# A change to a kernel

A Trainium2 kernel in raw Bass. Each change is traced through the code before it is run; then its result is given, and at the end why.

## The inputs

From the reference program:

~~~python
kernel_name = 'mk_conv_attn_hybrid_d4_conv_nchw256_r4_ad93f4'
~~~

The reference program's inputs, by name, type and shape:

~~~text
x: float32 [8, 64, 16, 16]
L0_conv_w_qkv: float32 [192, 64, 1, 1]
L0_conv_w_dw: float32 [192, 1, 5, 5]
L0_conv_w_pw: float32 [192, 8, 1, 1]
L0_conv_w_proj: float32 [64, 128, 1, 1]
L0_conv_bn_gamma: float32 [64]
L0_conv_bn_beta: float32 [64]
L0_conv_bn_mean: float32 [64]
L0_conv_bn_var: float32 [64]
L1_conv_weight: float32 [64, 64, 3, 3]
L2_attn_Wcq: float32 [64, 24]
L2_attn_q_norm_w: float32 [24]
L2_attn_Wq_nope: float32 [24, 512]
L2_attn_Wq_rope: float32 [24, 256]
L2_attn_Wckv: float32 [64, 32]
L2_attn_kv_norm_w: float32 [32]
L2_attn_Wk_nope: float32 [32, 512]
L2_attn_Wv: float32 [32, 512]
L2_attn_Wk_rope: float32 [64, 16]
L2_attn_W_imp: float32 [64, 1]
L2_attn_Wsel_k: float32 [64, 768]
L2_attn_Wsel_v: float32 [64, 512]
L2_attn_Wwin_k: float32 [64, 768]
L2_attn_Wwin_v: float32 [64, 512]
L2_attn_Wgate: float32 [64, 3]
L2_attn_Wproj: float32 [512, 64]
L2_ffn_router_w: float32 [8, 64]
L2_ffn_w1: float32 [8, 64, 64]
L2_ffn_b1: float32 [8, 64]
L2_ffn_w2: float32 [8, 64, 64]
L2_ffn_b2: float32 [8, 64]
L3_attn_w_qkv: float32 [64, 384]
L3_attn_w_out: float32 [128, 64]
L3_attn_b_out: float32 [64]
L3_ffn_Wr: float32 [64, 8]
L3_ffn_br: float32 [8]
L3_ffn_W1: float32 [8, 64, 128]
L3_ffn_b1: float32 [8, 128]
L3_ffn_W2: float32 [8, 128, 64]
L3_ffn_b2: float32 [8, 64]
L3_ffn_gamma: float32 [64]
L3_ffn_beta: float32 [64]
~~~

## The kernel

This version passes the check below. Parts that the changes do not touch are left out, as marked.

~~~python
from contextlib import ExitStack
import numpy as np
import concourse.bass as bass
from concourse import mybir
ALU = mybir.AluOpType
ACT = mybir.ActivationFunctionType
AX = mybir.AxisListType
F32 = mybir.dt.float32
BF16 = mybir.dt.bfloat16
P = 128
B, C, H, W = 8, 64, 16, 16
T = H * W
NT = T // P
PITCH = 20
HEADS, NOPE, ROPE, VDIM = 16, 32, 16, 32
CQ, CKV = 24, 32
HD = NOPE + ROPE
KEEP, WINDOW = 128, 32
NEG = -1.0e9
E, DE = 8, 64
# ... lines 21 to 42 left out
    at, out = 0, {}
# ... lines 44 to 47 left out
def build(nc, x_in, prep_in, early_in, late_in, masks_in, final_in, y_out):
    ctx = ExitStack()
    with ctx:
        def sb(name, shape, dt=F32):
            return ctx.enter_context(nc.sbuf_tensor(name, shape, dt))
        sems = {}
        def S(name):
            if name not in sems:
                sems[name] = ctx.enter_context(nc.semaphore("s_" + name))
            return sems[name]
# ... lines 58 to 61 left out
        late = sb("late", [P, ln])
# ... lines 63 to 66 left out
        kwT = sb("kwT", [P, HEADS, T])
        prep = pr[:, 1, :, :].rearrange("p a n -> p (a n)")[:, 0:pn]
        masks32 = kwT[:, :, :].rearrange("p h t -> p (h t)")[:, 0:mn]
        final = kwT[:, :, :].rearrange("p h t -> p (h t)")[:, 0:fn]
        def cst(name):
            for table, tile in ((eo, early), (lo, late), (mo, masks), (po, prep), (fo, final)):
                if name in table:
                    a, n = table[name]
                    return tile[:, a:a + n]
        ident, identb = cst("ident"), cst("identb")
# ... lines 77 to 81 left out
        f1 = cst("f1").rearrange("p (e m) -> p e m", e=E)
        f2 = cst("f2").rearrange("p (e m) -> p e m", e=E)
# ... lines 84 to 95 left out
        half = sb("half", [P, 1])
# ... lines 97 to 104 stand in the diff
        mv2 = sb("mv2", [P, 2, 2])
        gv2 = sb("gv2", [P, 2])
        mv = sb("mv", [P, 2, 2])
# ... lines 108 to 121 stand in the diff
        xnT = sb("xnT", [P, T])
# ... lines 123 to 126 left out
        cn = sb("cn", [P, NT, 64])
        cnT = sb("cnT", [P, T])
        gl = sb("gl", [P, BR])
        gs = sb("gs", [P, 8])
        gate = sb("gate", [P, BR])
        all_gates = sb("all_gates", [P, B, BR])
        k1n = sb("k1n", [P, T])
        k1h = sb("k1h", [P, T])
        cnH = sb("cnH", [P, T])
        xnH = sb("xnH", [P, T])
        selH = sb("selH", [P, KEEP])
        xp = sb("xp", [P, NT, C])
        xpT = sb("xpT", [P, T])
# ... lines 140 to 145 left out
        selT = sb("selT", [P, KEEP])
        k1T = sb("k1T", [P, T])
        qT = sb("qT", [P, HEADS, T])
        ksT = sb("ksT", [P, HEADS, KEEP])
        k1b = sb("k1b", [P, T], BF16)
        qb = sb("qb", [P, 2, 2, T], BF16)
        kwb = sb("kwb", [P, 2, 2, T], BF16)
        ksb = sb("ksb", [P, 2, 2, KEEP], BF16)
        v1 = sb("v1", [P, NT, HEADS * VDIM])
        vw = sb("vw", [P, NT, HEADS * VDIM])
        vs = sb("vs", [P, HEADS * VDIM])
        mx = sb("mx", [P, NT, HB])
        mh = sb("mh", [P, NT, P], BF16)
# ... lines 159 to 167 left out
        c8 = sb("c8", [P, NT, 8])
# ... lines 169 to 183 left out
        x4 = sb("x4", [P, NT, C])
        x4T = sb("x4T", [P, T])
        all_t4 = sb("all_t4", [P, B, NT, C])
        all_x4 = sb("all_x4", [P, B, NT, C])
        xbar = sb("xbar", [P, B])
        lr = sb("lr", [P, E])
        rw = sb("rw", [P, E])
        rt = sb("rt", [P, 12])
        load = sb("load", [P, E])
        r8 = sb("r8", [P, E, E])
        r8b = sb("r8b", [P, E, E])
# ... lines 195 to 207 stand in the diff
        PV = bank("pv")
        heads = [bank("heads0"), bank("heads1")]
        SA, SB_, SC = bank("side_a"), bank("side_b"), bank("side_c")
        def window(i, dy, dx):
            return img[i][:, dy:dy + H, dx:dx + W]
        PAIRS = HEADS // 2
        PAIR_UNITS = 7
        VALUES = [("v1", 0), ("v1", 1), ("vw", 0), ("vw", 1), ("vs", 0)]
        UNITS = PAIR_UNITS * PAIRS + len(VALUES) + 1
        MAX_OUT = {"max0": (0, HEADS, 2, P), "max1": (HB, HEADS, 1, T), "max2": (2 * HEADS, 2 * HEADS, 2, P),
                   "max3": (HB + 2 * HEADS, HEADS, 1, BAND)}
        MAX_PARTS = {"max0": [(0, 0, 0, 0, P), (0, 1, 2 * P, 0, P)], "max1": [(1, 0, 0, 0, T)],
# ... lines 220 to 234 stand in the diff
                value = (kind, k) in VALUES
                unit_plan.append((r_, HEAD_UNITS + unit_at if value else unit_at - len(VALUES), kind, k))
                unit_at += 1
        unit_plan = [[u[1:] for u in unit_plan if u[0] == r_] for r_ in range(ROUNDS)]
        assert unit_at == UNITS
        def starts(image, n):
            return n >= 0 or type(image) is not int or image > 0
        block = ctx.enter_context(nc.Block())
        def run(eng, step):
# ... lines 244 to 248 left out
            step(None, B - 1, B - 2, B - 3)
            step(None, None, B - 1, B - 2)
            step(None, None, None, B - 1)
# ... lines 252 to 275 stand in the diff
            sp.dma_start(early[:, :], early_in).then_inc(S("early"), 16)
            sp.dma_start(late[:, :], late_in).then_inc(S("late"), 16)
            sp.dma_start(masks32, masks_in).then_inc(S("masks"), 16)
            with sp.Fori(0, B) as b:
                sp.wait_ge(S("x_free"), b + 1)
                for half_ in range(2):
# ... lines 282 to 291 stand in the diff
            pool.wait_ge(S("half"), 1)
# ... lines 293 to 313 left out
            def back(n, image):
                yield from idle(4)
                for t in range(NT):
                    pool.wait_ge(S("y_biased"), image * NT + t + 1)
                    nc.gpsimd.tensor_tensor(yb[:, t, :, :], yb[:, t, :, :],
                                            comb[:, t, :].unsqueeze(2).broadcast_to((P, E, C)), ALU.mult)\
                        .then_inc(S("y_weighted"), 1)
                yield
# ... lines 322 to 328 stand in the diff
                def side():
                    if fresh is not None:
                        yield from front(fresh + 1)
                    elif prev is not None:
                        yield from idle(OUT_ROUND + 1)
                    if prev is not None:
                        yield from back(prev + 1, prev)
                def add_branches(of, g):
                    pool.wait_ge(S("branch_out"), of * 12 + 3 * g + 3)
                    if g == 0 and starts(of, -1):
                        pool.wait_ge(S("attn_out"), of)
                    nc.gpsimd.tensor_tensor(oT[:, g, :], ob[:, g % 2, 0, :], ob[:, g % 2, 1, :], ALU.add)\
                        .then_inc(S("pool_add"), 1)
                    pool.wait_ge(S("pool_add"), of * 4 + g + 1)
# ... lines 343 to 356 stand in the diff
        @block.tensor
        def _(pe):
            wide = [ring[0], ring[1], heads[0], heads[1]]
# ... lines 360 to 371 left out
            pe.wait_ge(S("late"), 16)
# ... lines 373 to 483 left out
            def back(n, image):
# ... lines 485 to 513 left out
                pe.matmul(SA[:, 0:T], cst("q3"), xpT[:, :], start=True, stop=True)
                for t in range(NT):
# ... lines 516 to 522 stand in the diff
                    m = pe.matmul(SA[:, 0:P], kvf[:, t, P:2 * P], kvf[:, t, 0:P], start=(t == 0),
# ... lines 524 to 539 left out
                m.then_inc(S("token_mean"), 1)
                yield
            def step(fresh, nxt, image, prev):
                def side():
                    if fresh is not None:
                        yield from front(fresh + 1)
                    elif prev is not None:
                        yield from idle(OUT_ROUND + 1)
                    if prev is not None:
                        yield from back(prev + 1, prev)
                def units(of, u, kind, k):
                    dst = heads[u % 2]
                    if u >= 2 or starts(of, -1):
                        pe.wait_ge(S("unit_free"), of * UNITS + u - 1)
                    if kind == "q":
                        if k == 0:
                            pe.wait_ge(S("handed"), of * 5 + 5)
                        for i in range(2):
                            m = pe.matmul(dst[:, i * T:(i + 1) * T], w_q[:, 2 * k + i, :], cnH[:, :],
                                          start=True, stop=True)
                    elif kind == "kw":
# ... lines 561 to 567 left out
                    elif kind == "turn":
                        after(of + 1, "mh_ready")
                        pe.sem_inc(S("pe_gap"), 1)
# ... lines 571 to 573 left out
                    elif kind[0] == "v":
                        src = {"v1": cnH, "vw": xnH, "vs": selH}[kind]
                        m = pe.matmul(dst[:, :], src[:, k * P:(k + 1) * P], cst("w_v1" if kind == "v1" else "w_v"),
                                      start=True, stop=True)
                    else:
                        if kind == "max0":
                            pe.wait_ge(S("heads_bf16"), of * 3 * PAIRS + 3 * k + 3)
# ... lines 581 to 589 stand in the diff
                                                  start=False, stop=True)
                                elif br == 2:
                                    m = pe.matmul(out, identb, cst("band_s" if qt == 0 else "band_s1"),
                                                  start=False, stop=True)
                    m.then_inc(S("unit_full"), 1)
                def fold(out, br, h, q_, nq, stop):
                    r = br * HEADS + h
                    return pe.matmul(out, pick[:, r:r + 1].broadcast_to((P, P)), mT[:, q_:q_ + nq],
                                     start=False, stop=stop)
# ... lines 599 to 604 stand in the diff
                    if t >= 2 or starts(image, -1):
# ... lines 606 to 666 left out
                def main(r):
                    if r < SCORE_UNITS:
                        scores(r)
# ... lines 670 to 716 stand in the diff
                for name in names:
                    act.wait_ge(S(name), n)
            def front(n, image):
# ... lines 720 to 727 left out
                act.activation(vtok[:, :, C:P], kv_tok(SA, C), ACT.Copy).then_inc(S("kv_ready"), 1)
# ... lines 729 to 732 left out
                act.activation(xnT[0:C, :], SA[0:C, 0:T], ACT.Copy).then_inc(S("xnT1"), 1)
# ... lines 734 to 755 left out
            def back(n, image):
                yield
                after(n, "xn2_turned")
                act.activation(xpT[0:C, :], SB_[0:C, 0:T], ACT.Copy).then_inc(S("xnT2"), 1)
                yield
                after(n, "logit_max")
                for t in range(NT):
                    act.activation(pe8[:, t, :], SA[:, t * E:(t + 1) * E], ACT.Exp, bias=c8[:, t, 1:2],
                                   accum_out=c8[:, t, 2:3]).then_inc(S("logit_exp"), 1)
                yield
                for u in range(2):
                    act.wait_ge(S("hidden"), image * 2 + u + 1)
                    for i in range(2):
                        a = act.activation(hm[:, 2 * u + i, :], (SC, SB_)[u][:, i * T:(i + 1) * T], ACT.Gelu,
                                           bias=cst("b1")[:, 2 * u + i:2 * u + i + 1])
                a.then_inc(S("gelu1"), 1)
                yield from idle(4)
                after(n, "xn3_turned")
                act.activation(xpT[0:C, :], SB_[0:C, 0:T], ACT.Copy).then_inc(S("xnT3"), 1)
# ... lines 775 to 781 stand in the diff
                act.wait_ge(S("xbar_kept"), n)
                act.sem_inc(S("sc_free"), 1)
                yield
            def step(fresh, nxt, image, prev):
                def side():
                    if fresh is not None:
                        yield from front(fresh + 1, fresh)
                    elif prev is not None:
                        yield from idle(OUT_ROUND + 1)
                    if prev is not None:
                        yield from back(prev + 1, prev)
                def units(of, u, kind, k):
                    if kind in ("q", "kw", "ks"):
                        i = ("q", "kw", "ks").index(kind)
                        src, dst = ((qT, qb), (kwT, kwb), (ksT, ksb))[i]
# ... lines 797 to 805 stand in the diff
                        act.wait_ge(S("unit_free"), of * UNITS + u)
                        if kind == "turn":
                            if image is not None:
                                act.wait_ge(S("scores"), image * SCORE_UNITS + SCORE_UNITS)
                            act.activation(mT[:, :], heads[u % 2][:, 0:P].bitcast(BF16), ACT.Copy)\
# ... lines 811 to 816 stand in the diff
                            dst = {"v1": v1[:, k, :], "vw": vw[:, k, :], "vs": vs[:, :]}[kind]
                            act.activation(dst, heads[u % 2][:, :], ACT.Copy).then_inc(S("unit_free"), 1)
                def main(r):
                    if r == 0:
                        act.wait_ge(S("handed"), image * 5 + 5)
                        if starts(image, -1):
                            act.wait_ge(S("scores"), image * SCORE_UNITS)
                        act.activation(k1T[:, :], k1h[:, :], ACT.Copy).then_inc(S("k1T_taken"), 1)
                    if r < SCORE_UNITS:
                        hp, i = r // 4, r % 4
                        g = hp // 2
                        if hp % 2 == 0 and i == 0 and (g >= 2 or starts(image, -1)):
                            act.wait_ge(S("weighed"), image * 12 + 3 * (g - 1))
                        w = 2 * BAND if i == 3 else 512
# ... lines 831 to 863 stand in the diff
            count = [0]
            def link(ins):
                count[0] += 1
                ins.then_inc(S("dve_chain"), 1)
                dve.wait_ge(S("dve_chain"), count[0])
# ... lines 869 to 875 stand in the diff
            link(V.memset(vtok[:, :, P:P + 1], 1.0))
            dve.sem_inc(S("x_free"), 1)
            dve.wait_ge(S("prep"), 16)
            dve.wait_ge(S("early"), 16)
            V.tensor_tensor(scaled[:, :, :], cst("wi_kv").unsqueeze(1).broadcast_to((P, 26, C)),
                            dw_kv.unsqueeze(2).broadcast_to((P, 26, C)), ALU.mult).then_inc(S("scaled"), 1)
# ... lines 882 to 888 left out
            V.tensor_scalar(bnc[:, 0:1], bn[:, 3:4], 1e-5, None, ALU.add).then_inc(S("bn_var"), 1)
# ... lines 890 to 909 left out
            def tok(src):
                return src[:, 0:NT * C].rearrange("p (t c) -> p t c", t=NT)
# ... lines 912 to 936 left out
            def layer_stats(t, st_, mv_, which):
                for i in range(NT):
                    a = V.bn_stats(st_[:, i, :], t[:, i, :])
                link(a)
                for i in range(NT):
                    a = V.bn_aggr(mv_[:, i, :], st_[:, i, :])
                link(a)
                V.tensor_scalar(mv_[:, :, 1], mv_[:, :, 1], 1e-5, None, ALU.add).then_inc(S(f"ln{which}_var"), 1)
            def layer_apply(n, t, mv_, gv_, out, which):
                after(n, f"ln{which}_rstd")
                for i in range(NT):
                    a = V.tensor_scalar(out[:, i, :], t[:, i, :], mv_[:, i, 0:1], gv_[:, i:i + 1],
                                        ALU.subtract, ALU.mult)
                if which < 5:
                    a.then_inc(S(f"xn{which}"), 1)
                else:
                    link(a)
            def front(n, image):
                dve.wait_ge(S("x_loaded"), image * 32 + 32)
                group_stats(xin, 1)
# ... lines 957 to 962 stand in the diff
# ... lines 963 to 965 left out
                V.tensor_copy(kv1[:, :], SA[:, 0:T]).then_inc(S("kv1_copied"), 1)
# ... lines 967 to 976 left out
                V.tensor_tensor(o0[:, :], SA[:, 0:T], rec0[:, :], ALU.mult).then_inc(S("o0_ready"), 1)
# ... lines 978 to 1044 left out
                V.tensor_copy(k1n[32:64, :], cnT[32:64, :]).then_inc(S("k1n"), 1)
# ... lines 1046 to 1058 left out
            def back(n, image):
# ... lines 1060 to 1111 left out
                link(V.tensor_tensor(kq, k3, k3, ALU.mult))
# ... lines 1113 to 1119 stand in the diff
                V.tensor_tensor(kq, k3, bc(2), ALU.mult).then_inc(S("kv3_normed"), 1)
# ... lines 1121 to 1137 left out
            def step(fresh, nxt, image, prev):
                restart()
                def side():
                    if fresh is not None:
                        yield from front(fresh + 1, fresh)
                    elif prev is not None:
                        yield from idle(OUT_ROUND + 1)
                    if prev is not None:
                        yield from back(prev + 1, prev)
                def units(of, u, kind, k):
                    mx_flat = mx[:, :, :].rearrange("p t c -> p (t c)")
# ... lines 1149 to 1158 stand in the diff
                        dve.sem_inc(S("heads_ready"), 1)
                    elif kind in MAX_PARTS:
                        dve.wait_ge(S("unit_full"), of * UNITS + u + 1)
                        first, apart, parts, keys = MAX_OUT[kind]
                        a = V.tensor_reduce(mx_flat[:, first:first + parts * apart]
                                            .rearrange("p (a b) -> p a b", a=parts)[:, :, 2 * k:2 * k + 2],
# ... lines 1165 to 1171 stand in the diff
                                                   in1=mh[:, :, 0:HB], op0=ALU.mult, op1=ALU.subtract)\
                                .then_inc(S("mh_ready"), 1)
                def branch(of, u):
                    g, br = u // 3, u % 3
                    dve.wait_ge(S("weighed"), of * 12 + u + 1)
                    if br == 0 and (g >= 2 or starts(of, -1)):
                        dve.wait_ge(S("o_summed"), of * 4 + g - 1)
                    link(V.reciprocal(rden[:, :], PV[:, T:2 * T]))
                    V.scalar_tensor_tensor(out=ob[:, g % 2, br, :], in0=PV[:, 0:T], scalar=gate[:, br:br + 1],
# ... lines 1181 to 1188 stand in the diff
                    if r == OUT_ROUND:
                        if starts(image, -1):
                            dve.wait_ge(S("branch_out"), image * 12)
# ... lines 1192 to 1204 stand in the diff
            link(V.tensor_reduce(rt[R, 0:1], lr[R, :], AX.X, ALU.max))
            V.tensor_scalar(rt[R, 1:2], rt[R, 0:1], -1.0, None, ALU.mult).then_inc(S("route_max"), 1)
            dve.wait_ge(S("route_exp"), 1)
            link(V.reciprocal(rt[R, 3:4], rt[R, 2:3]))
            V.tensor_scalar(rw[R, :], rw[R, :], rt[R, 3:4], None, ALU.mult).then_inc(S("route1"), 1)
            dve.wait_ge(S("route_load"), 1)
# ... lines 1211 to 1217 left out
            V.tensor_scalar(rt[R, 5:6], rt[R, 4:5], -1.0, None, ALU.mult).then_inc(S("route_max"), 1)
            dve.wait_ge(S("route_exp"), 2)
# ... lines 1220 to 1230 left out
            V.tensor_scalar(rt[R, 9:10], rt[R, 8:9], -1.0, None, ALU.mult).then_inc(S("route_max"), 1)
            dve.wait_ge(S("route_exp"), 3)
            link(V.tensor_tensor(rw[R, :], rw[R, :], load[R, :], ALU.mult))
            link(V.tensor_reduce(rt[R, 10:11], rw[R, :], AX.X, ALU.add))
            link(V.reciprocal(rt[R, 11:12], rt[R, 10:11]))
            link(V.tensor_scalar(rw[R, :], rw[R, :], rt[R, 11:12], float(T), ALU.mult, ALU.mult))
# ... lines 1237 to 1263 stand in the diff
    k = {}
    k["ident"] = (i == j).astype(f)
# ... lines 1266 to 1270 left out
    key = np.arange(T)[None, :]
# ... lines 1272 to 1295 left out
    at = 0
# ... lines 1297 to 1307 left out
    order = np.arange(192).reshape(8, 3, 8).transpose(1, 0, 2).reshape(192)
# ... lines 1309 to 1384 left out
def kernel(**inputs):
# ... lines 1386 to 1390 left out
    args = [nc.dram_tensor("in_" + k, v.shape, mybir.dt.from_np(v.dtype), kind="ExternalInput").ap()
            for k, v in arrays.items()]
    args.append(nc.dram_tensor("y", (B, C, T), F32, kind="ExternalOutput").ap())
# ... lines 1394 to 1396 left out
~~~

## The check

Each version is built for the chip and then run in the instruction-level simulator with its race detector on. The run must end, and the outputs must be finite and agree with the reference within bounds. A version can fail by a data race, a semaphore race, a deadlock, NaN or inf, wrong values, a read of memory that it has not written, or a refusal by the build. The simulator fills memory that was never written with NaN and refuses most reads of bytes that still belong to an earlier tile.

## Change 1, to the kernel above

~~~diff
--- before.py
+++ after.py
@@ -97,8 +97,9 @@
         onesk = sb("onesk", [P, 32])
         meank = sb("meank", [P, P])
         xin = sb("xin", [P, T])
-        xs = sb("xs", [P, T])
-        xg = sb("xg", [P, T])
+        keep5 = sb("keep5", [P, 5, T])
+        xs, xg, kv1, q0, o0 = [keep5[:, i, :] for i in range(5)]
+        kept = [keep5[:, 0:2, :], keep5[:, 2:4, :], keep5[:, 4, :].rearrange("p (h t) -> p h t", h=2)]
         img = [sb(f"img{i}", [P, PITCH, PITCH]) for i in range(2)]
         st = sb("st", [P, 2, 6])
         st2 = sb("st2", [P, 2, 6])
@@ -108,14 +109,11 @@
         gm = sb("gm", [P, 2])
         gv = sb("gv", [P, 2])
         gt = sb("gt", [P, 2])
-        kv1 = sb("kv1", [P, T])
-        q0 = sb("q0", [P, T])
         ktok = sb("ktok", [P, NT, P])
         vtok = sb("vtok", [P, NT, P + 1])
         kvm = sb("kvm", [P, P])
         ksm = sb("ksm", [P, P])
         den0, rec0 = xg, kv1
-        o0 = sb("o0", [P, T])
         x1 = sb("x1", [P, T])
         t1n = sb("t1n", [P, NT, C])
         xn = sb("xn", [P, NT, C])
@@ -195,13 +193,14 @@
         wd = sb("wd", [P, B, E])
         wdiag = sb("wdiag", [P, B, E])
         ksf = ksT[:, :, :].rearrange("p h t -> p (h t)")
-        x4c = ksf[:, 0:T]
-        w2s = ksf[:, T:T + E * C].rearrange("p (e c) -> p e c", e=E)
-        fb2s = sb("fb2s", [P, C])
-        hf = qT[:, 0:E, :]
+        x4c = [ksf[:, i * T:(i + 1) * T] for i in range(2)]
+        w2s = [ksf[:, 2 * T + i * E * C:2 * T + (i + 1) * E * C].rearrange("p (e c) -> p e c", e=E) for i in range(2)]
+        fb2s = [sb(f"fb2s{i}", [P, C]) for i in range(2)]
+        hf = [qT[:, i * E:(i + 1) * E, :] for i in range(2)]
+        x4s = [x4, xp]
         obf = ob[:, :, :, :].rearrange("p g r t -> p (g r t)")
-        yf, yo, tf = [obf[:, i * NT * C:(i + 1) * NT * C].rearrange("p (t c) -> p t c", t=NT) for i in range(3)]
-        yc = obf[0:C, 3 * NT * C:3 * NT * C + T]
+        yf, yo, *tf = [obf[:, i * NT * C:(i + 1) * NT * C].rearrange("p (t c) -> p t c", t=NT) for i in range(4)]
+        yc = [obf[0:C, 4 * NT * C + i * T:4 * NT * C + (i + 1) * T] for i in range(2)]
         def bank(name):
             return ctx.enter_context(nc.psum_tensor(name, [P, 512], F32))
         ring = [bank("ring0"), bank("ring1")]
@@ -220,15 +219,23 @@
                      "max2": [(0, 2, 0, 0, P), (1, 1, 2 * P, 0, P)], "max3": [(1, 2, 0, T - BAND, BAND)]}
         SCORE_UNITS = 4 * PAIRS
         WEIGH_AT = {8 * g + 8 + d: 3 * g + i for g in range(4) for i, d in enumerate((1, 4, 7))}
-        LATE_ROUND, OUT_ROUND = 2, 4
+        OUT_ROUND = 4
         ROUNDS = 37
+        SIDE_STAGES = (1, 1, 1, 1, 1, 1, 1, 1, 1, 1, 1, 1, 1, 1, 1, 1, 1, 1, 1, 1, 1, 1, 1, 1, 1, 1, 1, 1, 1, 1, 0, 0, 1, 1, 1, 1, 1)
+        PE_ORDER, DVE_ORDER, ACT_ORDER, POOL_ORDER = 'aus', 'aus', 'aus', 'as'
         HEAD_UNITS = UNITS - len(VALUES)
-        at_round = {r: [VALUES[v] for v in vs_] for r, vs_ in enumerate(((0,), (1,), (4,), (2, 3)))}
-        for k in range(PAIRS):
-            for d, kinds in enumerate((("q", "kw"), ("ks",), (), ("max0", "max1"), ("max2", "max3"))):
-                r_ = 4 * k + 4 + d if k < PAIRS - 1 else (32, 33, 33, 34, 35)[d]
-                at_round.setdefault(r_, []).extend((kind, k) for kind in kinds)
-        at_round[36] = [("turn", 0)]
+        at_round = {}
+        for r_, value in zip((0, 1, 3, 3, 2), VALUES):
+            at_round.setdefault(r_, []).append(value)
+        HEADS_AT = (4, 8, 12, 16, 20, 24, 28, 26)
+        HEADS_AFTER = dict(q=0, kw=0, ks=0, max0=2, max1=2, max2=3, max3=3)
+        KEPT = PAIRS - 1
+        PAIR_ORDER = sorted(range(PAIRS), key=lambda k: HEADS_AT[k])
+        slot = {k: i % 2 for i, k in enumerate(PAIR_ORDER)}
+        for k in PAIR_ORDER:
+            for kind, d in HEADS_AFTER.items():
+                at_round.setdefault(HEADS_AT[k] + d, []).append((kind, k))
+        at_round.setdefault(33, []).append(("turn", 0))
         unit_plan, unit_at = [], 0
         for r_ in range(ROUNDS):
             for kind, k in at_round.get(r_, []):
@@ -252,24 +259,33 @@
         def idle(n):
             for _ in range(n):
                 yield
-        def rounds(main, late, units, nxt, image, prev, side, units_first=()):
-            def attention(r):
-                if late and prev is not None:
-                    late(r)
-                if main and image is not None:
-                    main(r)
+        def rounds(order, main, late, units, nxt, image, prev, side):
             for r in range(ROUNDS):
-                if r not in units_first:
-                    attention(r)
-                for u, kind, k in unit_plan[r]:
-                    of = image if kind in ("v1", "vw", "vs") else nxt
-                    if units and of is not None:
-                        units(of, u, kind, k)
-                if r in units_first:
-                    attention(r)
-                next(side, None)
+                for part in order:
+                    if part == "a" and late and prev is not None:
+                        late(r)
+                    if part == "a" and main and image is not None:
+                        main(r)
+                    if part == "u" and units:
+                        for u, kind, k in unit_plan[r]:
+                            of = image if kind in ("v1", "vw", "vs") else nxt
+                            if of is not None:
+                                units(of, u, kind, k)
+                    if part == "s":
+                        for _ in range(SIDE_STAGES[r]):
+                            next(side, None)
             for _ in side:
                 pass
+        def second_loop(eng, turn):
+            for b in (-1, 0, 1):
+                turn(b, b % 2)
+            with eng.Fori(1, B // 2 - 1) as i:
+                for parity in range(2):
+                    turn(eng.snap(2 * i + parity), parity)
+            for b in (B - 2, B - 1, B, B + 1):
+                turn(b, b % 2)
+        def there(image):
+            return type(image) is not int or 0 <= image < B
         @block.sync
         def _(sp):
             sp.dma_start(prep, prep_in).then_inc(S("prep"), 16)
@@ -282,10 +298,12 @@
                     sp.dma_start(xin[half_ * C:(half_ + 1) * C, :], x_in[b]).then_inc(S("x_loaded"), 16)
             sp.wait_ge(S("attention_done"), 1)
             sp.dma_start(final, final_in).then_inc(S("final"), 16)
-            with sp.Fori(0, B) as b:
-                sp.wait_ge(S("y_copied"), b + 1)
-                sp.dma_start(y_out[b], yc[:, :]).then_inc(S("y_stored"), 16)
-            sp.wait_ge(S("y_stored"), 16 * (B + 1))
+            with sp.Fori(0, B // 2) as i:
+                for parity in range(2):
+                    sp.wait_ge(S("y_copied"), 2 * i + parity + 1)
+                    sp.dma_start(y_out[2 * i + parity], yc[parity]).then_inc(S(f"y_stored{parity}"), 16)
+            for parity in range(2):
+                sp.wait_ge(S(f"y_stored{parity}"), 16 * (B // 2))
         @block.gpsimd
         def _(pool):
             nc.gpsimd.memset(half[:, :], -0.5).then_inc(S("half"), 1)
@@ -322,7 +340,7 @@
                 rsqrt(n, gv2[:, :], mv2[:, :, 1], "ln3_var", "ln3_rstd")
                 yield from idle(3)
                 rsqrt(n, n3[:, 2, :], n3[:, 1, :], "n3_var", "n3_rstd")
-                yield from idle(6)
+                yield from idle(4)
                 rsqrt(n, gv2[:, :], mv2[:, :, 1], "ln4_var", "ln4_rstd")
                 yield
             def step(fresh, nxt, image, prev):
@@ -343,14 +361,14 @@
                     nc.gpsimd.tensor_tensor(oT[:, g, :], oT[:, g, :], ob[:, g % 2, 2, :], ALU.add)\
                         .then_inc(S("o_summed"), 1)
                 def late(r):
-                    if r == LATE_ROUND:
+                    if WEIGH_AT.get(r + ROUNDS) == 11:
                         add_branches(prev, 3)
                     if r == OUT_ROUND:
                         back_first(prev + 1)
                 def main(r):
                     if WEIGH_AT.get(r, 0) % 3 == 2:
                         add_branches(image, WEIGH_AT[r] // 3)
-                rounds(main, late, None, nxt, image, prev, side())
+                rounds(POOL_ORDER, main, late, None, nxt, image, prev, side())
             run(pool, step)
             with pool.Fori(0, B) as b:
                 rsqrt(b + 1, gv[:, :], mv[:, :, 1], "ln5_var", "ln5_rstd")
@@ -516,7 +534,7 @@
                     m = pe.matmul(SB_[:, t * T:(t + 1) * T], xpT[:, t * P:(t + 1) * P], cst("kv3"),
                                   start=True, stop=True)
                 m.then_inc(S("qkv3"), 1)
-                yield from idle(4)
+                yield from idle(2)
                 after(n, "kv3_normed", "q3_copied")
                 kvf = kvq[:, :, :, :].rearrange("p t g d -> p t (g d)")
                 for t in range(NT):
@@ -581,9 +599,9 @@
                         for qt, br, at, key0, keys in MAX_PARTS[kind]:
                             for i in range(2):
                                 out = dst[:, at + i * keys:at + (i + 1) * keys]
-                                rhs = (k1b[:, key0:key0 + keys], ksb[:, k % 2, i, :],
-                                       kwb[:, k % 2, i, key0:key0 + keys])[br]
-                                m = pe.matmul(out, qb[:, k % 2, i, qt * P:(qt + 1) * P], rhs,
+                                rhs = (k1b[:, key0:key0 + keys], ksb[:, slot[k], i, :],
+                                       kwb[:, slot[k], i, key0:key0 + keys])[br]
+                                m = pe.matmul(out, qb[:, slot[k], i, qt * P:(qt + 1) * P], rhs,
                                               start=True, stop=(br == 1))
                                 if br == 0:
                                     m = pe.matmul(out[:, keys - P:keys], identb, cst("causal_s"),
@@ -599,6 +617,8 @@
                 def scores(t):
                     hp, i = t // 4, t % 4
                     h0 = 2 * hp
+                    if hp == KEPT and i == 0:
+                        pe.wait_ge(S("moved"), image * 3 + 3)
                     dst = ring[t % 2]
                     if t == 0:
                         after(image + 1, "mT", "k1T_taken")
@@ -670,47 +690,68 @@
                     if r in WEIGH_AT:
                         weigh(image, WEIGH_AT[r])
                 def late(r):
-                    if r == LATE_ROUND:
-                        weigh(prev, 11)
+                    if r + ROUNDS in WEIGH_AT:
+                        weigh(prev, WEIGH_AT[r + ROUNDS])
                     if r == OUT_ROUND:
                         back_first(prev + 1, prev)
-                rounds(main, late, units, nxt, image, prev, side(), units_first=(0,))
+                rounds(PE_ORDER, main, late, units, nxt, image, prev, side())
             run(pe, step)
-            pe.wait_ge(S("final"), 16)
-            pe.wait_ge(S("xbar_kept"), B)
-            pe.matmul(SB_[0:B, 0:E], xbar[:, :], cst("r3"), start=True, stop=True).then_inc(S("route_logits"), 1)
-            pe.wait_ge(S("route1"), 1)
-            pe.matmul(SB_[0:B, 16:16 + E], meank[0:B, 0:B], rw[0:B, :], start=True, stop=True)\
-                .then_inc(S("route_load"), 1)
-            pe.wait_ge(S("route2"), 1)
-            pe.matmul(SA[:, 0:B * E], meank[:, :], wdiag[:, :, :].rearrange("p b e -> p (b e)"),
-                      start=True, stop=True).then_inc(S("route_bc"), 1)
-            with pe.Fori(0, B) as b:
-                n = pe.snap(b + 1)
-                pe.wait_ge(S("x4_fetched"), n)
+            def turn_in(b, parity):
+                pe.wait_ge(S("x4_fetched"), b + 1)
                 pe.sem_inc(S("pe_gap"), 1)
                 for t in range(NT):
-                    m = pe.transpose(SA[0:C, T + t * P:T + (t + 1) * P], x4[:, t, :], ident)
+                    m = pe.transpose(SA[0:C, t * P:(t + 1) * P], x4s[parity][:, t, :], ident)
                 m.then_inc(S("x4_turned"), 1)
-                pe.wait_ge(S("x4c"), n)
-                pe.wait_ge(S("f_in"), n)
+            def hidden(b, parity):
+                pe.wait_ge(S("x4c"), b + 1)
                 for e in range(E):
-                    m = pe.matmul(wide[e // 2][:, (e % 2) * T:(e % 2 + 1) * T], f1[:, e, :], x4c[:, :],
+                    if e % 2 == 0 and (type(b) is not int or b > 0):
+                        pe.wait_ge(S("f_gelu"), b * E - E + e + 2)
+                    m = pe.matmul(wide[e // 2][:, (e % 2) * T:(e % 2 + 1) * T], f1[:, e, :], x4c[parity][:, :],
                                   start=True, stop=True)
                     if e % 2:
                         m.then_inc(S("f_hidden"), 1)
+            def experts(b, parity):
+                pe.wait_ge(S("f_in"), b + 1)
                 pe.wait_ge(S("f_gelu"), b * E + E)
+                if type(b) is not int or b > 0:
+                    pe.wait_ge(S("f_read"), b)
                 for t in range(NT):
                     for e in range(E):
-                        m = pe.matmul(SB_[:, t * C:(t + 1) * C], hf[:, e, t * P:(t + 1) * P], w2s[:, e, :],
-                                      start=(e == 0), stop=False)
-                    m = pe.matmul(SB_[:, t * C:(t + 1) * C], meank[:, :], fb2s[:, :], start=False, stop=True)
+                        m = pe.matmul(SB_[:, t * C:(t + 1) * C], hf[parity][:, e, t * P:(t + 1) * P],
+                                      w2s[parity][:, e, :], start=(e == 0), stop=False)
+                    m = pe.matmul(SB_[:, t * C:(t + 1) * C], meank[:, :], fb2s[parity][:, :], start=False, stop=True)
                 m.then_inc(S("f_out"), 1)
-                pe.wait_ge(S("tf_ready"), n)
+            def turn_out(b, parity):
+                pe.wait_ge(S("tf_ready"), b + 1)
+                if type(b) is not int or b > 0:
+                    pe.wait_ge(S("y_copied"), b)
                 pe.sem_inc(S("pe_gap"), 1)
                 for t in range(NT):
-                    m = pe.transpose(SA[0:C, t * P:(t + 1) * P], tf[:, t, :], ident)
+                    m = pe.transpose(SC[0:C, t * P:(t + 1) * P], tf[parity][:, t, :], ident)
                 m.then_inc(S("f_turned"), 1)
+            def route():
+                pe.wait_ge(S("xbar_kept"), B)
+                pe.matmul(SB_[0:B, 0:E], xbar[:, :], cst("r3"), start=True, stop=True).then_inc(S("route_logits"), 1)
+                pe.wait_ge(S("route1"), 1)
+                pe.matmul(SB_[0:B, 16:16 + E], meank[0:B, 0:B], rw[0:B, :], start=True, stop=True)\
+                    .then_inc(S("route_load"), 1)
+                pe.wait_ge(S("route2"), 1)
+                pe.matmul(PV[:, 0:B * E], meank[:, :], wdiag[:, :, :].rearrange("p b e -> p (b e)"),
+                          start=True, stop=True).then_inc(S("route_bc"), 1)
+            def turn(b, parity):
+                if there(b):
+                    hidden(b, parity)
+                if type(b) is int and b == 0:
+                    route()
+                if there(b - 1 if type(b) is int else b):
+                    experts(b - 1, 1 - parity)
+                if there(b + 1 if type(b) is int else b):
+                    turn_in(b + 1, 1 - parity)
+                if there(b - 2 if type(b) is int else b):
+                    turn_out(b - 2, parity)
+            pe.wait_ge(S("final"), 16)
+            second_loop(pe, turn)
         @block.scalar
         def _(act):
             def after(n, *names):
@@ -775,7 +816,7 @@
                 yield
                 after(n, "qkv3")
                 act.activation(q3[:, :], SA[:, 0:T], ACT.Copy).then_inc(S("q3_copied"), 1)
-                yield from idle(8)
+                yield from idle(6)
                 after(n, "token_mean")
                 slot = slice(image, image + 1) if type(image) is int else bass.ds(image, 1)
                 act.activation(xbar[0:C, slot], SC[0:C, 0:1], ACT.Copy).then_inc(S("xbar_kept"), 1)
@@ -797,9 +838,10 @@
                         if kind == "q" and k == 0:
                             hand_over(of)
                         act.wait_ge(S("heads_ready"), of * 3 * PAIRS + 3 * k + i + 1)
-                        if k >= 2:
-                            act.wait_ge(S("unit_full"), of * UNITS + last_max[k - 2] + 1)
-                        act.activation(dst[:, k % 2, :, :], src[:, 2 * k:2 * k + 2, :], ACT.Copy)\
+                        if k in last_max:
+                            act.wait_ge(S("unit_full"), of * UNITS + last_max[k] + 1)
+                        act.activation(dst[:, slot[k], :, :], kept[i] if k == KEPT else src[:, 2 * k:2 * k + 2, :],
+                                       ACT.Copy)\
                             .then_inc(S("heads_bf16"), 1)
                     elif kind == "turn" or kind[0] == "v":
                         act.wait_ge(S("unit_full"), of * UNITS + u + 1)
@@ -811,6 +853,9 @@
                                 .then_inc(S("unit_free"), 1)
                             act.wait_ge(S("unit_free"), of * UNITS + u + 1)
                             act.sem_inc(S("mT"), 1)
+                            for src_, dst in zip(kept, (qT, kwT, ksT)):
+                                act.activation(dst[:, 2 * KEPT:2 * KEPT + 2, :], src_, ACT.Copy)\
+                                    .then_inc(S("moved"), 1)
                         else:
                             if starts(of, -1):
                                 act.wait_ge(S("weighed"), of * 12 - {"v1": 2, "vs": 1, "vw": 0}[kind])
@@ -831,33 +876,39 @@
                         act.wait_ge(S("scores"), image * SCORE_UNITS + r + 1)
                         act.activation(pr[:, g % 2, hp % 2, 512 * i:512 * i + w], ring[r % 2][:, 0:w], ACT.Exp,
                                        scale=SCALE).then_inc(S("exp_done"), 1)
-                rounds(main, None, units, nxt, image, prev, side())
-            last_max = {k: u for units in unit_plan for u, kind, k in units if kind == "max3"}
+                rounds(ACT_ORDER, main, None, units, nxt, image, prev, side())
+            max3 = {k: u for units in unit_plan for u, kind, k in units if kind == "max3"}
+            last_max = {PAIR_ORDER[i]: max3[PAIR_ORDER[i - 2]] for i in range(2, PAIRS)}
             act.sem_inc(S("sc_free"), 1)
             run(act, step)
+            wide = [ring[0], ring[1], heads[0], heads[1]]
+            def route():
+                for k, (src, dst, sums) in enumerate(((lr, rw, rt[0:B, 2:3]), (rw, lr, rt[0:B, 6:7]), (lr, rw, None))):
+                    act.wait_ge(S("route_max"), k + 1)
+                    act.activation(dst[0:B, :], src[0:B, :], ACT.Exp, bias=rt[0:B, 4 * k + 1:4 * k + 2],
+                                   **({} if sums is None else {"accum_out": sums})).then_inc(S("route_exp"), 1)
+            def turn(b, parity):
+                if there(b):
+                    if type(b) is not int or b >= 2:
+                        act.wait_ge(S("f_out"), b - 1)
+                    for e in range(E):
+                        if e % 2 == 0:
+                            act.wait_ge(S("f_hidden"), b * 4 + e // 2 + 1)
+                        act.activation(hf[parity][:, e, :], wide[e // 2][:, (e % 2) * T:(e % 2 + 1) * T], ACT.Gelu,
+                                       bias=cst("fb1")[:, e:e + 1]).then_inc(S("f_gelu"), 1)
+                if there(b + 1 if type(b) is int else b):
+                    act.wait_ge(S("x4_turned"), b + 2)
+                    act.activation(x4c[1 - parity][0:C, :], SA[0:C, 0:T], ACT.Copy).then_inc(S("x4c"), 1)
+                if type(b) is int and b == -1:
+                    route()
+                if there(b - 2 if type(b) is int else b):
+                    act.wait_ge(S("f_turned"), b - 1)
+                    if type(b) is not int or b >= 4:
+                        stored = 16 * (b // 2 - 1) if type(b) is int else act.snap((b - parity) * 8 - 16)
+                        act.wait_ge(S(f"y_stored{parity}"), stored)
+                    act.activation(yc[parity], SC[0:C, 0:T], ACT.Copy).then_inc(S("y_copied"), 1)
             act.wait_ge(S("final"), 16)
-            act.wait_ge(S("route_max"), 1)
-            act.activation(rw[0:B, :], lr[0:B, :], ACT.Exp, bias=rt[0:B, 1:2], accum_out=rt[0:B, 2:3])\
-                .then_inc(S("route_exp"), 1)
-            act.wait_ge(S("route_max"), 2)
-            act.activation(lr[0:B, :], rw[0:B, :], ACT.Exp, bias=rt[0:B, 5:6], accum_out=rt[0:B, 6:7])\
-                .then_inc(S("route_exp"), 1)
-            act.wait_ge(S("route_max"), 3)
-            act.activation(rw[0:B, :], lr[0:B, :], ACT.Exp, bias=rt[0:B, 9:10]).then_inc(S("route_exp"), 1)
-            wide = [ring[0], ring[1], heads[0], heads[1]]
-            act.sem_inc(S("y_stored"), 16)
-            with act.Fori(0, B) as b:
-                n = act.snap(b + 1)
-                act.wait_ge(S("x4_turned"), n)
-                act.activation(x4c[0:C, :], SA[0:C, T:2 * T], ACT.Copy).then_inc(S("x4c"), 1)
-                for e in range(E):
-                    if e % 2 == 0:
-                        act.wait_ge(S("f_hidden"), b * 4 + e // 2 + 1)
-                    act.activation(hf[:, e, :], wide[e // 2][:, (e % 2) * T:(e % 2 + 1) * T], ACT.Gelu,
-                                   bias=cst("fb1")[:, e:e + 1]).then_inc(S("f_gelu"), 1)
-                act.wait_ge(S("f_turned"), n)
-                act.wait_ge(S("y_stored"), b * 16 + 16)
-                act.activation(yc[:, :], SA[0:C, 0:T], ACT.Copy).then_inc(S("y_copied"), 1)
+            second_loop(act, turn)
         @block.vector
         def _(dve):
             V = nc.vector
@@ -869,7 +920,7 @@
             def restart():
                 count[0] = 0
                 dve.sem_clear(S("dve_chain"))
-            for tile in (img[0], img[1], xnT, xpT, cnT, selT, cnH, xnH, selH, cn, k1n, xbar, mh, wdiag, fb2s, gs):
+            for tile in (img[0], img[1], xnT, xpT, cnT, selT, cnH, xnH, selH, cn, k1n, xbar, mh, wdiag, fb2s[0], fb2s[1], gs):
                 V.memset(tile[:], 0.0)
             V.memset(onesk[:, :], 1.0)
             V.memset(meank[:, :], 1.0 / T)
@@ -957,6 +1008,8 @@
                 yield
                 group_var(n, SB_, 1)
                 yield
+                if type(image) is not int or image >= 2:
+                    dve.wait_ge(S("moved"), image * 3 - 3)
                 group_apply(n, xin, 1)
                 V.tensor_scalar(xs[:, :], xin[:, :], bnc[:, 3:4], None, ALU.add).then_inc(S("x_free"), 1)
                 yield
@@ -1113,7 +1166,7 @@
                 link(V.tensor_reduce(n3[:, 1, :], kq, AX.X, ALU.add))
                 V.tensor_scalar(n3[:, 1, :], n3[:, 1, :], 1.0 / 16, 1e-5, ALU.mult, ALU.add)\
                     .then_inc(S("n3_var"), 1)
-                yield from idle(3)
+                yield
                 link(V.tensor_tensor(t3[:, :, :], t3[:, :, :], cst("bout").unsqueeze(1).broadcast_to((P, NT, C)),
                                      ALU.add))
                 after(n, "n3_rstd")
@@ -1149,10 +1202,14 @@
                     src = heads[u % 2]
                     if kind in ("q", "kw", "ks"):
                         dve.wait_ge(S("unit_full"), of * UNITS + u + 1)
-                        if kind == "q" and image is not None:
+                        if kind == "q" and k == KEPT:
+                            if starts(of, -1):
+                                dve.wait_ge(S("moved"), of * 3)
+                        elif kind == "q" and image is not None:
                             dve.wait_ge(S("scores"), image * SCORE_UNITS + 4 * k + 4)
                         dst, tab, w_ = {"q": (qT, "qtab", T), "kw": (kwT, "ktab", T), "ks": (ksT, "ktab", P)}[kind]
-                        link(V.tensor_tensor(dst[:, 2 * k:2 * k + 2, :],
+                        at = kept[("q", "kw", "ks").index(kind)] if k == KEPT else dst[:, 2 * k:2 * k + 2, :]
+                        link(V.tensor_tensor(at,
                                              src[:, 0:2 * w_].rearrange("p (h t) -> p h t", h=2),
                                              cst(tab)[:, 0:w_].unsqueeze(1).broadcast_to((P, 2, w_)), ALU.mult))
                         dve.sem_inc(S("unit_free"), 1)
@@ -1165,7 +1222,7 @@
                                             src[:, 0:2 * parts * keys].rearrange("p (a h t) -> p a h t", h=2, t=keys),
                                             AX.X, ALU.max)
                         a.then_inc(S("unit_free"), 1)
-                        if kind == "max3" and k == PAIRS - 1:
+                        if kind == "max3" and k == PAIR_ORDER[-1]:
                             dve.wait_ge(S("unit_free"), of * UNITS + u + 1)
                             link(V.tensor_scalar(mh[:, :, 0:HB], mx[:, :, :], -1.0, None, ALU.mult))
                             V.scalar_tensor_tensor(out=mh[:, :, HB:2 * HB], in0=mx[:, :, :], scalar=-1.0,
@@ -1181,8 +1238,8 @@
                                            in1=rden[:, :], op0=ALU.mult, op1=ALU.mult)\
                         .then_inc(S("branch_out"), 1)
                 def late(r):
-                    if r == LATE_ROUND:
-                        branch(prev, 11)
+                    if r + ROUNDS in WEIGH_AT:
+                        branch(prev, WEIGH_AT[r + ROUNDS])
                     if r == OUT_ROUND:
                         back_first(prev + 1, prev)
                 def main(r):
@@ -1192,13 +1249,51 @@
                         link(V.tensor_copy(gate[:, :], all_gates[:, image, :]))
                     if r in WEIGH_AT:
                         branch(image, WEIGH_AT[r])
-                rounds(main, late, units, nxt, image, prev, side(), units_first=range(ROUNDS))
+                rounds(DVE_ORDER, main, late, units, nxt, image, prev, side())
                 if image is not None and nxt is None:
                     dve.sem_inc(S("attention_done"), 1)
             run(dve, step)
+            def fetch(b, parity):
+                if type(b) is not int or b >= 2:
+                    dve.wait_ge(S("x4_turned"), b - 1)
+                V.tensor_copy(x4s[parity][:, :, :], all_x4[:, b, :, :]).then_inc(S("x4_fetched"), 1)
+            def scale_weights(b, parity):
+                link(V.tensor_copy(c8[:, 0, :], wd[:, b, :]))
+                V.tensor_tensor(w2s[parity][:, :, :], f2, c8[:, 0, :].unsqueeze(2).broadcast_to((P, E, C)), ALU.mult)
+                link(V.tensor_tensor(c8[0:E, 1, :], c8[0:E, 0, :], ident[0:E, 0:E], ALU.mult))
+                link(V.tensor_reduce(rt[0:E, 0:1], c8[0:E, 1, :], AX.X, ALU.add))
+                link(V.tensor_scalar(fb2s[parity][0:E, :], cst("fb2")[0:E, :], rt[0:E, 0:1], float(T),
+                                     ALU.mult, ALU.mult))
+                dve.sem_inc(S("f_in"), 1)
+            def finish(b, parity):
+                dve.wait_ge(S("f_out"), b + 1)
+                link(V.tensor_tensor(yf[:, :, :], tok(SB_), all_x4[:, b, :, :], ALU.add))
+                dve.sem_inc(S("f_read"), 1)
+                layer_stats(yf, st, mv, 5)
+                layer_apply(b + 1, yf, mv, gv, yo, 5)
+                link(V.tensor_tensor(yo[:, :, :], yo[:, :, :], cst("gamma").unsqueeze(1).broadcast_to((P, NT, C)),
+                                     ALU.mult))
+                link(V.tensor_tensor(yo[:, :, :], yo[:, :, :], cst("beta").unsqueeze(1).broadcast_to((P, NT, C)),
+                                     ALU.add))
+                if type(b) is not int or b >= 2:
+                    dve.wait_ge(S("f_turned"), b - 1)
+                V.tensor_tensor(tf[parity][:, :, :], yo[:, :, :], all_t4[:, b, :, :], ALU.add)\
+                    .then_inc(S("tf_ready"), 1)
+            def turn(b, parity):
+                if type(b) is not int or b >= 0:
+                    restart()
+                if there(b - 1 if type(b) is int else b):
+                    finish(b - 1, 1 - parity)
+                if type(b) is not int or 0 <= b and b + 2 < B:
+                    fetch(b + 2, parity)
+                if type(b) is not int or 0 <= b + 1 < B:
+                    scale_weights(b + 1, 1 - parity)
             dve.wait_ge(S("final"), 16)
             restart()
-            V.memset(x4c, 0.0)
+            for parity in range(2):
+                V.memset(x4c[parity], 0.0)
+            dve.wait_ge(S("token_mean"), B)
+            fetch(0, 0)
             R = slice(0, B)
             dve.wait_ge(S("route_logits"), 1)
             link(V.tensor_tensor(lr[R, :], SB_[R, 0:E], cst("br3")[R, :], ALU.add))
@@ -1237,27 +1332,9 @@
             V.tensor_tensor(wdiag[R], rw[R, :].unsqueeze(1).broadcast_to((B, B, E)),
                             ident[R, 0:B].unsqueeze(2).broadcast_to((B, B, E)), ALU.mult).then_inc(S("route2"), 1)
             dve.wait_ge(S("route_bc"), 1)
-            link(V.tensor_copy(wd[:, :, :], SA[:, 0:B * E].rearrange("p (b e) -> p b e", b=B)))
-            with dve.Fori(0, B) as b:
-                restart()
-                n = dve.snap(b + 1)
-                V.tensor_copy(x4[:, :, :], all_x4[:, b, :, :]).then_inc(S("x4_fetched"), 1)
-                link(V.tensor_copy(c8[:, 0, :], wd[:, b, :]))
-                V.tensor_tensor(w2s[:, :, :], f2, c8[:, 0, :].unsqueeze(2).broadcast_to((P, E, C)), ALU.mult)
-                link(V.tensor_tensor(c8[0:E, 1, :], c8[0:E, 0, :], ident[0:E, 0:E], ALU.mult))
-                link(V.tensor_reduce(rt[0:E, 0:1], c8[0:E, 1, :], AX.X, ALU.add))
-                link(V.tensor_scalar(fb2s[0:E, :], cst("fb2")[0:E, :], rt[0:E, 0:1], float(T), ALU.mult, ALU.mult))
-                dve.sem_inc(S("f_in"), 1)
-                dve.wait_ge(S("f_out"), n)
-                link(V.tensor_tensor(yf[:, :, :], tok(SB_), all_x4[:, b, :, :], ALU.add))
-                layer_stats(yf, st, mv, 5)
-                layer_apply(n, yf, mv, gv, yo, 5)
-                link(V.tensor_tensor(yo[:, :, :], yo[:, :, :], cst("gamma").unsqueeze(1).broadcast_to((P, NT, C)),
-                                     ALU.mult))
-                link(V.tensor_tensor(yo[:, :, :], yo[:, :, :], cst("beta").unsqueeze(1).broadcast_to((P, NT, C)),
-                                     ALU.add))
-                V.tensor_tensor(tf[:, :, :], yo[:, :, :], all_t4[:, b, :, :], ALU.add).then_inc(S("tf_ready"), 1)
-                dve.wait_ge(S("y_copied"), n)
+            link(V.tensor_copy(wd[:, :, :], PV[:, 0:B * E].rearrange("p (b e) -> p b e", b=B)))
+            fetch(1, 1)
+            second_loop(dve, turn)
 def _shape_constants():
     f = np.float32
     i, j = np.arange(P)[:, None], np.arange(P)[None, :]
~~~

### Trace

1. The hunks in order.
- SBUF: `xs, xg, kv1, q0, o0` become slices of `keep5` [P, 5, T]; `kept` gives three views over them.
- `kv1`, `q0` and `o0` lose their own tensors.
- The second-phase views `x4c`, `w2s`, `fb2s`, `hf`, `x4s`, `tf`, `yc` are doubled.
- Plan: `SIDE_STAGES`, the order strings, `HEADS_AT`, `HEADS_AFTER`, `KEPT`, `PAIR_ORDER`, `slot`, and a new `at_round`.
- `rounds` takes an order; `second_loop` and `there` are new.
- SP: `y_stored0` and `y_stored1` replace `y_stored`.
- Pool: the late test and `idle(4)`.
- PE: `idle(2)`, `slot[k]` operands, a wait on `moved`, late weighing, and a second loop using `SA`, `SB_`, `SC`, `PV`.
- ACT: `last_max`, `slot`, copies out of `kept`, `moved` increments, second loop.
- DVE: memset list, a `moved` wait in `front`, `kept` as destination, the last-`max3` test by `PAIR_ORDER[-1]`, late branch, second loop.

2. Sizes of the new views. `keep5` is 5 x 256 fp32 per partition, equal to the five tensors removed. `fb2s` grows by one [P, 64], which is 256 bytes. `ksf` holds 16 x 128 = 2048 elements; `x4c` takes 0..511 and `w2s` takes 512..1535. `qT` has 16 heads; `hf` uses 0..7 and 8..15. `obf` uses indices `g % 2`, three branches and T, so at least 1536 elements; four views of 128 end at 512 and the two `yc` end at 1024. `kept[2]` is 256 elements split into 2 x 128, matching `ks` with `w_ = P`. All fit.

3. The plan by hand. `HEADS_AT = (4, 8, 12, 16, 20, 24, 28, 26)`, so sorting gives `PAIR_ORDER = [0, 1, 2, 3, 4, 5, 7, 6]`. `slot` is 0,1,0,1,0,1 for pairs 0..5, then 0 for pair 7 and 1 for pair 6.
Pair 7 has `q`, `kw`, `ks` in round 26, `max0` and `max1` in 28, `max2` and `max3` in 29. Pair 6 has `q`, `kw`, `ks` in 28, `max0` and `max1` in 30, `max2` and `max3` in 31. Pair 7 is appended first, so round 28 reads: pair 7 `max0`, `max1`, then pair 6 `q`, `kw`, `ks`. The turn is in round 33. The total is 7 x 8 + 5 + 1 = 62 = `UNITS`, so the assert holds. The number stored in each tuple is the pair index `k`, not its place in the order.

4. Question: do the semaphores that count pairs follow the new order? DVE ends each head unit with `dve.sem_inc(S("heads_ready"), 1)`, an increment in issue order. ACT's wait is a context line of the diff, unchanged: `act.wait_ge(S("heads_ready"), of * 3 * PAIRS + 3 * k + i + 1)`.
First image, `of = 0`. Pair 0 `q`: waits 1, the 1st increment. Pair 5 `ks`: waits 3*5+2+1 = 18, the 18th increment. Both agree.
Pair 7 `q` comes next in round 26 and is the 19th increment, yet ACT waits for 3*7+0+1 = 22. Pair 7's three units raise the semaphore only to 21. The 22nd increment is pair 6's `q` in round 28.
So ACT stands in round 26 until DVE has done pair 6's `q`.

5. Can DVE get there without ACT? In round 28, DVE's unit list begins with pair 7 `max0`. Its branch opens with `dve.wait_ge(S("unit_full"), of * UNITS + u + 1)`. That increment is PE's `m.then_inc(S("unit_full"), 1)` after the `max0` matmuls.
PE in front of `max0` does `pe.wait_ge(S("heads_bf16"), of * 3 * PAIRS + 3 * k + 3)`, a printed line the diff leaves alone. For pair 7 this is 24.
ACT raises `heads_bf16` once per converted unit; stuck before pair 7 `q`, it has given 18. Even pair 7 alone would bring it only to 21, so this second wait by itself also asks for pair 6's conversions ahead of their place.
PE issues its stream in program order, so pair 6's `q` matmuls, later in the same round-28 list, are never issued and DVE never sees their `unit_full`.

6. Looking for an escape. Might another writer raise `heads_ready` or `heads_bf16`? The printed increments are one per head unit on each, and `moved` is a separate semaphore incremented only in the turn, round 33. A different engine order does not help: `'aus'` on PE, DVE and ACT only arranges parts inside a round, and pair 7 `max0` precedes pair 6 `q` inside the one `u` part. Semaphores left from an earlier image cannot help, since the first `of` is 0 and starts from zero. The cycle is ACT (`heads_ready` 22) -> DVE (`unit_full` of pair 7 `max0`) -> PE (`heads_bf16` 24) -> ACT.

7. Buffer reuse for the same units. `last_max = {PAIR_ORDER[i]: max3[PAIR_ORDER[i - 2]]}` makes pair 7 wait for pair 4's `max3` and pair 6 for pair 5's; these match `slot` (pairs 4 and 7 on 0, 5 and 6 on 1). That part was adapted to the order, and it closes; only the two counted waits were not.

8. `kept` against the front. DVE writes `kept` in round 26, and front's DVE waits `moved >= image * 3 - 3` from image 2. Image 2 waits 3, which image 0's turn supplies. Whether the front's last reads of `xs`, `kv1` and `o0` end before round 26 depends on lines left out; no fault is claimed.

9. Late weighing. `WEIGH_AT` has keys up to 8*3+8+7 = 39, unit 11; 39 - 37 = 2, so round 2 of the next step does it on PE, DVE and Pool alike. Key 36 stays under 37. Consistent.

10. Second loop, first trips. PE `turn(-1)` turns in image 0 after `x4_fetched` 1 from `fetch(0, 0)`; ACT copies `x4c` and enters `route`; PE `hidden(0)` needs only `x4c` 1, then runs its `route`, whose `route_logits` DVE awaits. No cycle there. For `yc`, ACT at turn b = 4 writes image 2 and waits `y_stored0 >= 16`, one earlier store of that parity. For a register b = 5, parity 1: (5-1)*8-16 = 16, agreeing. The last turns b = 6..9 write images 4..7, waiting 32 at b = 6.

11. Weighing. The fault of steps 4 and 5 needs no special timing: the first image whose head units are scheduled stops at pair 7 on every schedule. No printed line gives a build refusal or a certain race before it. The forecast is a deadlock among ACT, DVE and PE over `heads_ready`, `unit_full` and `heads_bf16`.

Verdict before the run: it deadlocks (chance of passing: 3 in 100).

### Result

The version deadlocked.

~~~text
DeadlockException: Deadlock detected!
simulate(): machine quiescent with 53 timeline(s) still parked — deadlock:
  core 0 I-124: parked on SemWait { wait: SyncWait { sync_type: semaphore, id: 114, ant_name: Some("s_gn1_var"), wait_mode: sem_ge_imm, wait_value: Some(3), wait_reg: None }, receive_overhead_ns: 35 }
  core 0 I-4498: parked on SemWait { wait: SyncWait { sync_type: semaphore, id: 231, ant_name: Some("s_heads_ready"), wait_mode: sem_ge_imm, wait_value: Some(22), wait_reg: None }, receive_overhead_ns: 4 }
  core 0 I-6047: parked on SemWait { wait: SyncWait { sync_type: semaphore, id: 181, ant_name: Some("s_unit_full"), wait_mode: sem_ge_imm, wait_value: Some(46), wait_reg: None }, receive_overhead_ns: 7 }
[cut]
~~~

## Trying a fix

Steps 4 and 5 found it: `s_heads_ready` 22 is ACT's wait before pair 7's `q`, and `s_unit_full` 46 is DVE's for pair 7's `max0`, unit 45. Both pair counts, `heads_bf16` included, must use the place in `PAIR_ORDER`; `s_gn1_var` 3 likely only follows.

~~~diff
--- before.py
+++ after.py
@@ -596,5 +596,5 @@
                     else:
                         if kind == "max0":
-                            pe.wait_ge(S("heads_bf16"), of * 3 * PAIRS + 3 * k + 3)
+                            pe.wait_ge(S("heads_bf16"), of * 3 * PAIRS + 3 * PAIR_ORDER.index(k) + 3)
                         for qt, br, at, key0, keys in MAX_PARTS[kind]:
                             for i in range(2):
@@ -838,5 +838,5 @@
                         if kind == "q" and k == 0:
                             hand_over(of)
-                        act.wait_ge(S("heads_ready"), of * 3 * PAIRS + 3 * k + i + 1)
+                        act.wait_ge(S("heads_ready"), of * 3 * PAIRS + 3 * PAIR_ORDER.index(k) + i + 1)
                         if k in last_max:
                             act.wait_ge(S("unit_full"), of * UNITS + last_max[k] + 1)
~~~

Pair 7 now waits for 19, 20, 21 on `heads_ready` and 21 on `heads_bf16`; pair 6 waits for 22, 23, 24 and then 24, each the matching increment. DVE's `scores` wait rightly keeps `k`, since scores run in pair order. The patch adds no increment and no memory. What remains is a hidden second fault: reuse of `keep5` against left-out front lines, or a race in the second loop. Chance of passing: 83 in 100.

The patched version passed the check.

The run confirms that both pair counts can now be met and that nothing else in the version trips the check; it was not run on a chip. The patch cures the fault: each wait asks for the increment of its own producer and no later one, and nothing of the change is given up. The two edits were run only together, so neither is proven alone. The `s_gn1_var` reading rests on left-out lines.

## Why change 1 failed

A wait on a counting semaphore must ask for at least the place of its producer in issue order, and for no increment that itself depends on the wait. The pair number served as that place only because the old plan issued the pairs in numerical order, which protected both formulas. `HEADS_AT` ended that by putting pair 7 before pair 6, and `PAIR_ORDER` now carries the issue order.

On a chip (not run) the same waits cannot be met; the Trainium skill's page on debugging hangs names unsatisfiable semaphore waits as a cause of hangs.

The trace in hindsight. Step 4 decided it and step 5 closed the cycle through PE; both hold. Step 7 also holds: the buffer reuse had already been adapted to the new order. Step 8 left the `kept` reads open because lines are left out. The deadlock did not settle them; the patched version leaves those lines unchanged and passed the check.

To carry over. When a change reorders units that share a counting semaphore, recompute each wait's value from the new issue order, since a formula in the unit's index holds only while units are issued in index order.
